# A change to a kernel

A Trainium2 kernel in raw Bass. Each change is traced through the code before it is run; then its result is given, and at the end why.

## The inputs

The reference program's inputs, by name, type and shape:

~~~text
x: float32 [16, 256, 256]
ctx_1024: float32 [16, 256, 256]
g_xattn: float32 [1]
g_ffn: float32 [1]
L0_xattn_W_kv: float32 [512, 256]
L0_xattn_b_kv: float32 [512]
L0_xattn_W_out: float32 [256, 256]
L0_xattn_b_out: float32 [256]
L0_ffn_gate_w: float32 [8, 256]
L0_ffn_w1: float32 [8, 256, 1024]
L0_ffn_w2: float32 [8, 1024, 256]
~~~

## The kernel

This version passes the check below. Parts that the changes do not touch are left out, as marked.

~~~python
from contextlib import ExitStack
import concourse.bass as bass
from concourse import mybir
def flamingo_gated_block_kernel(nc, x, ctx_in, g_xattn, g_ffn, W_kv, b_kv, W_out, b_out, gate_w, w1, w2, out):
    fp32 = mybir.dt.float32
    bf16 = mybir.dt.bfloat16
    f32r = mybir.dt.float32r
    u32 = mybir.dt.uint32
    ALU = mybir.AluOpType
    ACT = mybir.ActivationFunctionType
    AX = mybir.AxisListType
    B, T, D = x.shape
    E, _, F = w1.shape
    P = 128
    H = 16
    DK = D // H
    CAP = 2 * T // E
    G = 4
    BG = B // G
    J = T // P
    TG = BG * J
    DC = D // P
    FC = F // P
    PR = BG // 2
    START, EARLY, LATE, FIRST_ROUTING, ROUTING = (11, 11), (12, 11), (12, 13), (9, 8), (4, 12)
    HR = 8
    HV, HP = max(LATE), H - min(ROUTING)
    EPS = 1e-5
    Q = 4
    FQ = F // Q
    NT = G * TG
    NE = G * E
    LAG = 3
    XB = 6
    N0 = E + LAG
    R0 = BG * E
    R2 = J * R0
    n1 = NT - N0 + 1
    gl = G - 1
    routing = lambda s: s % TG == 2 and s > TG
    summed = lambda t: 0 < t < N0
    heads = lambda t: (START if t == 0 else FIRST_ROUTING if t == N0 - 1 else EARLY if t < N0 - 1 else
                       ROUTING if routing(t) else LATE)
    Sc_count = lambda t: t + 1 + min(t, N0 - 1)
    quarters = lambda s: [divmod(i, Q) for i in range(3 * s + (s > 0), min(3 * s + 4, Q * E) + (s == N0 - 2))] if s < N0 - 1 else []
    assert 2 * CAP == P and TG == E and BG == 4 and n1 == NE - E - 2
    x_t = x.rearrange("b (j p) c -> (b j) p c", p=P)
    c_t = ctx_in.rearrange("b (j p) c -> (b j) p c", p=P)
    o_t = out.rearrange("b (j p) c -> (b j) p c", p=P)
    out_rows = out.rearrange("b t c -> (b t) c")
    w1_q = w1.rearrange("e (c p) (q f) -> e q p c f", p=P, q=Q)
    w2_d = w2.rearrange("e (f p) d -> e p f d", p=P)
    w1x_d = nc.dram_tensor("w1_parts", [E * Q, P, 2, DC, FQ], fp32).ap()
    xn_d = [nc.dram_tensor(f"xn_scratch{g}", [TG * P, D], fp32).ap() for g in range(G)]
    es = ExitStack()
    with es:
        def sb(name, shape, dt=fp32):
            return es.enter_context(nc.sbuf_tensor(name, shape, dt))
        def sb_overlaid(first, second):
            with nc.sbuf_tensor(*first) as one:
                pass
            return one, sb(*second)
        def sem(name):
            return es.enter_context(nc.semaphore(name))
        def sems(name, k):
            return [sem(f"{name}{i}") for i in range(k)]
        ident = sb("ident", [P, P])
        minus_ident = sb("minus_ident", [P, P], f32r)
        ones_b = sb("ones_b", [3, P], bf16)
        neg_half = sb("neg_half", [P, 2])
        tanh_g = sb("tanh_g", [P, 2])
        gates = sb("gates", [P, 2])
        row_base = sb("row_base", [P, 2, PR])
        wkvT = sb("wkvT", [P, DC, 2 * D])
        woT = sb("woT", [P, DC, D])
        gwT = sb("gwT", [P, DC, E])
        bias_b = sb("bias_b", [3, 3 * D], bf16)
        xt = sb("xt", [P, XB, D])
        ct = sb("ct", [P, 2, D])
        ctT = sb("ctT", [P, DC, P])
        q = sb("q", [P, 2, D])
        kvs = sb("kvs", [P, 2, 2 * D])
        hp1, prod_v = sb_overlaid(("hp1", [P, HV * DK * DK], f32r), ("prod_v", [P, HV * DK * DK], fp32))
        prod_p = sb("prod_p", [P, HP * DK * DK])
        wrow = prod_v[:, 0:6 * D].rearrange("p (a c) -> p a c", c=D)
        bias_row = prod_v[0:1, 6 * D:9 * D]
        gwrow = prod_v[0:E, 9 * D:10 * D]
        bias_pc = prod_p[0:1, :].bitcast(bf16)[:, 0:9 * D].rearrange("o (k n) -> o k n", k=3)
        tree_a = sb("tree_a", [P, HP * DK * 8])
        tree_b = sb("tree_b", [P, HP * DK * 4])
        tree_c = sb("tree_c", [P, HP * DK * 2])
        S = sb("S", [P, H * DK])
        Sc = sb("Sc", [P, H * DK])
        Ex = sb("Ex", [P, H * DK])
        den = sb("den", [P, H])
        co = sb("co", [P, D])
        con = sb("con", [P, D])
        coT = sb("coT", [P, DC, P])
        x2 = sb("x2", [P, 2, D])
        x_junk = sb("x_junk", [P, D])
        x_sum = sb("x_sum", [P, 1])
        sum_max = sb("sum_max", [P, HR])
        x_mean = sb("x_mean", [P, 4])
        x_square = sb("x_square", [P, 1])
        x_shift = sb("x_shift", [P, 1])
        eps = sb("eps", [P, 1])
        exp_warm = sb("exp_warm", [P, 1])
        x2_sum = sb("x2_sum", [P, 1])
        x2_square = sb("x2_square", [P, 1])
        x2_mean = sb("x2_mean", [P, 2])
        x2_shift = sb("x2_shift", [P, 1])
        ve = sb("ve", [P, 2])
        rs = sb("rs", [P, 2, 2])
        xn = sb("xn", [P, 2, D])
        xnT = sb("xnT", [P, DC, P])
        lg = sb("lg", [P, J, BG, E])
        lgs = sb("lgs", [P, J, BG, E])
        pe_ = sb("pe_", [P, J, BG, E])
        gsum = sb("gsum", [P, J * BG])
        pr = sb("pr", [P, J, BG, E])
        work = sb("work", [R2, P])
        top_p = sb("top_p", [R2, CAP])
        top_i = sb("top_i", [R2, CAP], u32)
        top_f = sb("top_f", [R2, CAP])
        late_p = sb("late_p", [R0, CAP])
        late_f = sb("late_f", [R0, CAP])
        earlier = sb("earlier", [R0, CAP])
        id_gap = sb("id_gap", [R0, CAP])
        lists2 = sb("lists2", [R0, 2, 2, CAP])
        spare = sb("spare", [P, 1])
        ids = sb("ids", [P, 2, PR * E], u32)
        gts = sb("gts", [P, 2, PR * E])
        xg = sb("xg", [P, 2, PR, D])
        xin = sb("xin", [P, 2, 2, DC, BG * CAP], f32r)
        hl, hT = sb_overlaid(("hl", [P, 2, FC, BG * CAP], f32r), ("hT", [P, 2, FC, BG * CAP], fp32))
        w1in, w1s = sb_overlaid(("w1in", [P, Q, 2, DC, FQ], fp32), ("w1s", [P, Q, 2, DC, FQ], f32r))
        w2l, w2s = sb_overlaid(("w2l", [P, 2, FC, D], f32r), ("w2s", [P, 2, FC, D], fp32))
        w1raw = sb("w1raw", [P, 2, Q, DC, FQ])
        w2h = sb("w2h", [P, FC, D], f32r)
        hp0, prod_s = sb_overlaid(("hp0", [P, FC, BG * CAP], f32r), ("prod_s", [P, DK * HR * DK], fp32))
        hh = [hp0[:, :, :], hp1[:, 0:FC * BG * CAP].rearrange("p (f n) -> p f n", f=FC)]
        ys = sb("ys", [P, 2, PR, D])
        bank = [es.enter_context(nc.psum_tensor(f"bank{i}", [P, 512], fp32)) for i in range(8)]
        KV, S0, S1, HB, YB, XT = bank[0:2], bank[2], bank[3], bank[4:6], bank[6], bank[7]
        LB = HB + [XT]
        SP = YB[:, 0:HR * DK]
        rest_loaded = sem("rest_loaded")
        setup_loaded, setup_b, gates_loaded, gates_tanh = sem("setup_loaded"), sem("setup_b"), sem("gates_loaded"), sem("gates_tanh")
        ident_ready, consts_ready, base_ready = sem("ident_ready"), sem("consts_ready"), sem("base_ready")
        setup_t, setup_ev = sem("setup_t"), sem("setup_ev")
        bias_rows, bias_step, bias_moved = sem("bias_rows"), sem("bias_step"), sem("bias_moved")
        grec_ready, eps_ready, ve_set, shift_ready = sem("grec_ready"), sem("eps_ready"), sem("ve_set"), sem("shift_ready")
        shift2_ready = sem("shift2_ready")
        x_loaded, c_loaded = sems("x_loaded", XB), sems("c_loaded", 2)
        ctT_psum, ctT_ready, kv_psum, kvs_ready = sem("ctT_psum"), sem("ctT_ready"), sem("kv_psum"), sem("kvs_ready")
# ... lines 156 to 160 left out
        Sv_done, Sp_done, mx_done, Sc_ready, E_ready, den_done, rden_done = (
            sem("Sv_done"), sem("Sp_done"), sem("mx_done"), sem("Sc_ready"), sem("E_ready"), sem("den_done"), sem("rden_done"))
        cov_done, cop_done, con_ready = sem("cov_done"), sem("cop_done"), sem("con_ready")
# ... lines 164 to 183 left out
        def _(sp):
            def load_x(t):
                if t >= XB:
                    sp.wait_ge(x2_ready, t - XB + 1)
                sp.dma_start(xt[:, t % XB, :], x_t[t]).then_inc(x_loaded[t % XB], 16)
            def load_c(t):
                if t >= 2:
                    sp.wait_ge(ctT_psum, t - 1)
                sp.dma_start(ct[:, t % 2, :], c_t[t]).then_inc(c_loaded[t % 2], 16)
            def store_x2(t):
                sp.wait_ge(x2_ready, t + 1)
                sp.dma_start(o_t[t], x2[:, t % 2, :]).then_inc(x2_stored[t % 2], 16)
            def store_xn(t):
                sp.wait_ge(xn_ready, t + 1)
                sp.dma_start(xn_d[t // TG][P * (t % TG):P * (t % TG) + P, :], xn[:, t % 2, :]).then_inc(xn_stored[t % 2], 16)
            def load_w1(n, k):
                if n > 0:
                    sp.wait_ge(h_psum, Q * (n - 1) + k + 1)
                sp.dma_start(w1in[:, k], w1x_d[Q * (n % E) + k]).then_inc(w1_loaded[k], 16)
            def load_raw(e, k):
                if e > 1:
                    sp.wait_ge(low_psum, Q * (e - 2) + k + 1)
                sp.dma_start(w1raw[:, e % 2, k], w1_q[e, k]).then_inc(raw_loaded[e % 2][k], 16)
            def store_parts(e, k):
                sp.wait_ge(low_made, Q * e + k + 1)
                sp.dma_start(w1x_d[Q * e + k], w1s[:, k].bitcast(fp32)).then_inc(parts_stored[k], 16)
            def load_w2(n):
                if n >= 2:
                    sp.wait_ge(y_psum, 2 * (n - 1))
                sp.dma_start(w2s[:, n % 2, :, :], w2_d[n % E]).then_inc(w2_loaded[n % 2], 16)
# ... lines 214 to 236 left out
            for s in range(NT):
                n = s - N0
                if s + 3 < NT:
                    load_c(s + 3)
                if s == N0 - 1:
                    for k in range(Q):
                        sp.wait_ge(parts_stored[k], 16 * E)
# ... lines 244 to 247 left out
                if s + 4 < NT:
                    load_x(s + 4)
                for e, k in quarters(s)[0:1]:
                    store_parts(e, k)
                    if e + 2 < E:
                        load_raw(e + 2, k)
                if 2 <= s <= NT + 1:
                    store_xn(s - 2)
                for e, k in quarters(s)[1:]:
                    store_parts(e, k)
                    if e + 2 < E:
# ... lines 259 to 283 left out
        def _(pool):
# ... lines 285 to 300 left out
            def rsqrt(n):
                if n < NT:
                    pool.wait_ge(vex_ready, n + 1)
                if n >= 4:
                    pool.wait_ge(ve_ready, n - 3)
                if n >= 2:
                    pool.wait_ge(q_ready, min(n - 1, NT))
                if n >= 6:
                    pool.wait_ge(xn_ready, n - 5)
                pool.tensor_tensor(rs[:, n % 2, :], ve[:, :], neg_half[:, :], ALU.pow).then_inc(rs_ready, 1)
            def scores(t):
                hk = heads(t)[0]
                qi = q[:, t % 2, :].rearrange("p (h d) -> p h d", d=DK)[:, hk:H, :]
                Kv = kvs[:, t % 2, 0:D].rearrange("p (t d) -> p t d", d=DK)
                pool.wait_ge(q_ready, t + 1)
                pool.wait_ge(kvs_ready, t + 1)
                if t > 0:
                    pool.wait_ge(Sc_ready, Sc_count(t - 1))
                share(H - hk, Kv, qi, S[:, hk * DK:H * DK], 2 * t, Sp_done, 1 if t == 0 else t + 2 if routing(t) else None)
            def values(t):
                hc = heads(t)[1]
                Vv = kvs[:, t % 2, D:2 * D].rearrange("p (d t) -> p d t", t=DK)
                Ev = Ex[:, :].rearrange("p (h t) -> p h t", t=DK)[:, hc:H, :]
                pool.wait_ge(E_ready, t + 1)
                if t > 0:
                    pool.wait_ge(con_ready, t)
                share(H - hc, Vv, Ev, co[:, hc * DK:H * DK], 2 * t + 1, cop_done)
            def gather(n):
                g, e = n // E, n % E
                if e == 0:
                    pool.wait_ge(ids_ready, 2 * (g + 1))
                    for stored in xn_stored:
                        pool.wait_ge(stored, 16 * (TG // 2) * (g + 1))
                if n >= 2:
                    pool.wait_ge(xt_psum, n - 1)
                for p in range(PR):
                    pool.indirect_dma_start(out=xg[:, n % 2, p, :], out_offset=None, in_=xn_d[g][:, :],
                                            in_offset=bass.IndirectOffsetOnAxis(ap=ids[:, g % 2, p * E + e:p * E + e + 1], axis=0)
                                            ).then_inc(xg_loaded[n % 2][p], 16)
            def add_rows(n):
                g, e = n // E, n % E
                if e == 0:
                    for stored in x2_stored:
                        pool.wait_ge(stored, 16 * (TG // 2) * (g + 1))
                for p in range(PR):
                    pool.wait_ge(y_ready, 2 * n + p + 1)
                    if n > 0:
                        pool.wait_ge(added[p], 16 * n)
                    pool.indirect_dma_start(out=out_rows[:, :],
                                            out_offset=bass.IndirectOffsetOnAxis(ap=ids[:, g % 2, p * E + e:p * E + e + 1], axis=0),
                                            in_=ys[:, n % 2, p, :], in_offset=None, element_offset=g * TG * P * D,
                                            compute_op=ALU.add).then_inc(added[p], 16)
            def rows_in(s):
                m = s - E - 1
                if m >= 0 and m % E != 0 and m < NE:
                    gather(m)
            def first_rows_in(s):
                m = s - E - 2
                if m >= 0 and m % E == 0 and m < NE:
                    gather(m)
            def rows_out(s):
                if 0 <= s - N0 - 2 < NE:
                    add_rows(s - N0 - 2)
            pool.memset(neg_half[:, :], -0.5).then_inc(consts_ready, 1)
            pool.memset(ident[:, :], 0.0).then_inc(ident_ready, 1)
# ... lines 366 to 380 left out
            for s in range(NT):
                scores(s)
                if not routing(s):
                    rsqrt(s + 2)
                rows_out(s)
                first_rows_in(s)
                if not routing(s):
                    rows_in(s)
                values(s)
                if routing(s):
                    rows_in(s)
            rsqrt(NT + 2)
# ... lines 393 to 406 left out
        def _(dve):
            def wait_apart(sem, value):
                dve.wait_ge(sem, value)
                dve.memset(spare[:, :], 0.0)
            def products(heads, in0, in1, dst, n, done):
                full = [P, heads, DK, DK]
                in0, in1 = in0.unsqueeze(1).broadcast_to(full), in1.unsqueeze(2).broadcast_to(full)
                pv = prod_v[:, 0:heads * DK * DK].rearrange("p (h a b) -> p h a b", a=DK, b=DK)
                dve.tensor_tensor(pv, in0, in1, ALU.mult).then_inc(prodv_s, 1)
                dve.wait_ge(prodv_s, n + 1)
                dve.tensor_reduce(dst, prod_v[:, 0:heads * DK * DK].rearrange("p (r b) -> p r b", b=DK), axis=AX.X, op=ALU.add).then_inc(done, 1)
            def summed_products(t, half):
# ... lines 419 to 423 left out
                if half == 0:
                    dve.wait_ge(kv_psum, t + 1)
                    dve.wait_ge(q_ready, t + 1)
                    if t > 1:
                        dve.wait_ge(sums_psum, t - 1)
                else:
                    dve.wait_ge(kvs_ready, t + 1)
                dve.tensor_tensor(pv, Kp, qi, ALU.mult).then_inc(prods_ready, 1)
            def residual(t):
                dve.wait_ge(wo_psum, t + 1)
                if t >= 2:
                    dve.wait_ge(x2_stored[t % 2], 16 * (t // 2))
                dve.scalar_tensor_tensor(x2[:, t % 2, :], S0[:, 0:D], tanh_g[:, 0:1], xt[:, t % XB, :],
                                         ALU.mult, ALU.add).then_inc(x2_ready, 1)
            def tile(t):
# ... lines 439 to 442 left out
                Vp = kvp[:, D:2 * D].rearrange("p (d t) -> p d t", t=DK)
                h0 = HR if summed(t) else 0
                qi = q[:, t % 2, :].rearrange("p (h d) -> p h d", d=DK)[:, h0:hk, :]
                Ev = Ex[:, :].rearrange("p (h t) -> p h t", t=DK)
                dve.wait_ge(kvs_ready, t + 1)
                dve.wait_ge(q_ready, t + 1)
                products(hk - h0, Kp, qi, S[:, h0 * DK:hk * DK], 2 * t, Sv_done)
                if summed(t + 1):
                    summed_products(t + 1, 0)
                if routing(t):
                    choose_tokens(t // TG - 1)
                if t > 0:
                    dve.wait_ge(E_ready, t)
                Sv = S[:, :].rearrange("p (h t) -> p h t", t=DK)
                Sd = Sc[:, :].rearrange("p (h t) -> p h t", t=DK)
                if summed(t):
                    dve.wait_ge(sums_psum, t)
                    Sm = SP.rearrange("p (h t) -> p h t", t=DK)
                    dve.reduce_max(sum_max[:, :], Sm, AX.X).then_inc(mx_done, 1)
                    dve.wait_ge(mx_done, Sc_count(t) - 1)
                    dve.tensor_tensor(Sd[:, 0:HR], Sm, sum_max[:, :].unsqueeze(2).broadcast_to([P, HR, DK]),
                                      ALU.subtract).then_inc(Sc_ready, 1)
                dve.wait_ge(Sp_done, t + 1)
                dve.wait_ge(Sv_done, t + 1)
                dve.reduce_max(row_max[:, h0:H], Sv[:, h0:H], AX.X).then_inc(mx_done, 1)
                dve.wait_ge(mx_done, Sc_count(t))
                dve.tensor_tensor(Sd[:, h0:H], Sv[:, h0:H], row_max[:, h0:H].unsqueeze(2).broadcast_to([P, H - h0, DK]),
                                  ALU.subtract).then_inc(Sc_ready, 1)
                if summed(t + 1):
                    summed_products(t + 1, 1)
                if t > 0:
                    residual(t - 1)
                if routing(t):
                    routes(t // TG - 1)
                dve.wait_ge(E_ready, t + 1)
                dve.tensor_reduce(den[:, :], Ev, axis=AX.X, op=ALU.add).then_inc(den_done, 1)
                products(hc, Vp, Ev[:, 0:hc, :], co[:, 0:hc * DK], 2 * t + 1, cov_done)
                if 0 <= t - N0 + 1:
                    low_tokens(t - N0 + 1)
                if routing(t + 1):
                    gate_start(t // TG - 1)
                dve.wait_ge(den_done, t + 1)
                dve.reciprocal(row_rec, den[:, :]).then_inc(rden_done, 1)
# ... lines 486 to 490 left out
                dve.tensor_tensor(con[:, :].rearrange("p (h d) -> p h d", d=DK), co[:, :].rearrange("p (h d) -> p h d", d=DK),
                                  row_rec.unsqueeze(2).broadcast_to([P, H, DK]), ALU.mult).then_inc(con_ready, 1)
            v8 = lambda m: m[:, :, :, :].rearrange("p j b e -> p (j b) e")
            gmx, grec = KV[1][:, 2 * H:2 * H + J * BG], KV[1][:, 3 * H:3 * H + J * BG]
            bc = lambda m: m.unsqueeze(2).broadcast_to([P, J * BG, E])
            def gate_start(g):
                dve.wait_ge(lg_ready, TG * (g + 1))
                dve.reduce_max(gmx, v8(lg), AX.X).then_inc(gstep, 1)
                dve.wait_ge(gstep, 3 * g + 1)
                dve.tensor_tensor(v8(lgs), v8(lg), bc(gmx), ALU.subtract).then_inc(gstep, 1)
            def gate_probs(g):
                dve.wait_ge(gexp_ready, g + 1)
                dve.reduce_sum(gsum[:, :], v8(pe_), AX.X).then_inc(gstep, 1)
                dve.wait_ge(gstep, 3 * g + 3)
                dve.reciprocal(grec, gsum[:, :]).then_inc(grec_ready, 1)
                dve.wait_ge(grec_ready, g + 1)
                dve.tensor_tensor(v8(pr), v8(pe_), bc(grec), ALU.mult).then_inc(pr_ready, 1)
            def take_probs(g):
                dve.wait_ge(prT_psum, g + 1)
                dve.tensor_copy(work[:, :], XT[0:R2, 0:P]).then_inc(work_ready, 1)
                wait_apart(work_ready, g + 1)
                if g > 0:
                    dve.wait_ge(route_psum, g)
            def top_rounds(g, rounds):
                for r in rounds:
                    n = g * (CAP // 8) + r
                    eight = slice(8 * r, 8 * r + 8)
                    dve.max(top_p[:, eight], work[:, :]).then_inc(found8, 1)
                    wait_apart(found8, n + 1)
                    if r < CAP // 8 - 1:
                        dve.max_index(top_i[:, eight], top_p[:, eight], work[:, :])
                        dve.match_replace(work[:, :], top_p[:, eight], work[:, :], -1.0).then_inc(round_done, 1)
                    else:
                        dve.max_index(top_i[:, eight], top_p[:, eight], work[:, :]).then_inc(round_done, 1)
                    wait_apart(round_done, n + 1)
            def lists_out(g):
                twice = lambda m: m.unsqueeze(1).broadcast_to([R0, 2, CAP])
                backward = lambda m: m[:, ::-1]
                dve.tensor_copy(top_f[:, :], top_i[:, :]).then_inc(index_cast, 1)
                dve.tensor_copy(late_p[:, :], top_p[R0:R2, :]).then_inc(late_moved, 1)
# ... lines 531 to 542 left out
            def choose_tokens(g):
                take_probs(g)
                top_rounds(g, range(CAP // 8))
                lists_out(g)
# ... lines 547 to 560 left out
            def low_tokens(n):
                dve.wait_ge(xh_ready, n + 1)
                dve.tensor_tensor(xin[:, n % 2, 1].rearrange("p c n -> p (c n)"), XT[:, :],
                                  xin[:, n % 2, 0].rearrange("p c n -> p (c n)").bitcast(fp32), ALU.subtract).then_inc(xin_ready, 1)
# ... lines 565 to 603 left out
            for t in range(NT):
                tile(t)
                if routing(t + 1):
                    gate_probs(t // TG - 1)
            residual(NT - 1)
            low_tokens(n1)
# ... lines 610 to 620 left out
        def _(act):
            def copy(dst, src, done):
                act.activation(dst, src, ACT.Copy).then_inc(done, 1)
            def take_ctT(t):
                act.wait_ge(ctT_psum, t + 1)
                copy(ctT[:, :, :].rearrange("p c t -> p (c t)"), S0[:, 0:D], ctT_ready)
            def take_kv(t):
                act.wait_ge(kv_psum, t + 1)
                if summed(t):
                    act.wait_ge(prods_ready, 2 * t - 1)
                if t >= 2:
                    act.wait_ge(cop_done, t - 1)
                copy(kvs[:, t % 2, :], KV[t % 2][:, :], kvs_ready)
            def exponentials(t):
                act.wait_ge(Sc_ready, Sc_count(t))
                if t > 0:
                    act.wait_ge(cov_done, t)
                    act.wait_ge(cop_done, t)
                act.activation(Ex[:, :], Sc[:, :], ACT.Exp, scale=DK ** -0.5).then_inc(E_ready, 1)
            def take_coT(t):
                act.wait_ge(coT_psum, t + 1)
                copy(coT[:, :, :].rearrange("p c t -> p (c t)"), S1[:, 0:D], coT_ready)
            def x_stats(t):
                act.wait_ge(x_loaded[t % XB], 16 * (t // XB) + 16)
                act.activation(x_junk[:, :], xt[:, t % XB, :], ACT.Copy, accum_out=x_sum[:, :]).then_inc(x_step, 1)
                act.wait_ge(x_step, 3 * t + 1)
                act.activation(x_mean[:, t % 4:t % 4 + 1], x_sum[:, :], ACT.Copy, scale=-1.0 / D).then_inc(x_step, 1)
                act.wait_ge(x_step, 3 * t + 2)
                act.activation(x_junk[:, :], xt[:, t % XB, :], ACT.Square, bias=x_mean[:, t % 4:t % 4 + 1],
                               accum_out=x_square[:, :]).then_inc(x_step, 1)
                act.wait_ge(x_step, 3 * t + 3)
                if t > 0:
                    act.wait_ge(rs_ready, t)
                act.activation(ve[:, 0:1], x_square[:, :], ACT.Identity, bias=eps[:, :], scale=1.0 / D).then_inc(vex_ready, 1)
            def x2_stats(t):
                act.wait_ge(x2_ready, t + 1)
                act.activation(x_junk[:, :], x2[:, t % 2, :], ACT.Copy, accum_out=x2_sum[:, :]).then_inc(x2_step, 1)
                act.wait_ge(x2_step, 3 * t + 1)
                act.activation(x2_mean[:, t % 2:t % 2 + 1], x2_sum[:, :], ACT.Copy, scale=-1.0 / D).then_inc(x2_step, 1)
                act.wait_ge(x2_step, 3 * t + 2)
                act.activation(x_junk[:, :], x2[:, t % 2, :], ACT.Square, bias=x2_mean[:, t % 2:t % 2 + 1],
                               accum_out=x2_square[:, :]).then_inc(x2_step, 1)
                act.wait_ge(x2_step, 3 * t + 3)
                act.wait_ge(rs_ready, t + 4)
                act.activation(ve[:, 1:2], x2_square[:, :], ACT.Identity, bias=eps[:, :], scale=1.0 / D).then_inc(ve_ready, 1)
            def make_q(t):
                act.wait_ge(rs_ready, t + 1)
                act.activation(x_shift[:, :], x_mean[:, t % 4:t % 4 + 1], ACT.Copy, scale=rs[:, t % 2, 0:1]).then_inc(shift_ready, 1)
                act.wait_ge(shift_ready, t + 1)
                if t >= 2:
                    act.wait_ge(Sv_done, t - 1)
                    act.wait_ge(Sp_done, t - 1)
                act.activation(q[:, t % 2, :], xt[:, t % XB, :], ACT.Identity, bias=x_shift[:, :], scale=rs[:, t % 2, 0:1]).then_inc(q_ready, 1)
            def make_xn(t):
                act.wait_ge(rs_ready, t + 5)
                act.activation(x2_shift[:, :], x2_mean[:, t % 2:t % 2 + 1], ACT.Copy, scale=rs[:, t % 2, 1:2]).then_inc(shift2_ready, 1)
                act.wait_ge(shift2_ready, t + 1)
                if t >= 2:
                    act.wait_ge(xnT_psum, t - 1)
                    act.wait_ge(xn_stored[t % 2], 16 * (t // 2))
                act.activation(xn[:, t % 2, :], x2[:, t % 2, :], ACT.Identity, bias=x2_shift[:, :], scale=rs[:, t % 2, 1:2]).then_inc(xn_ready, 1)
            def take_xnT(t):
                act.wait_ge(xnT_psum, t + 1)
                copy(xnT[:, :, :].rearrange("p c t -> p (c t)"), S1[:, 0:D], xnT_ready)
            def take_logits(t):
                act.wait_ge(lg_psum, t + 1)
                i = t % TG
                copy(lg[:, i % J, i // J, :], S1[:, D:D + E], lg_ready)
            def gate_exp(g):
                act.wait_ge(gstep, 3 * g + 2)
                act.activation(pe_[:, :, :, :].rearrange("p j b e -> p (j b e)"),
                               lgs[:, :, :, :].rearrange("p j b e -> p (j b e)"), ACT.Exp).then_inc(gexp_ready, 1)
            def take_xh(n):
                act.wait_ge(xt_psum, n + 1)
                copy(xin[:, n % 2, 0].rearrange("p c n -> p (c n)"), XT[:, :], xh_ready)
            def gelu(n, k):
                act.wait_ge(h_psum, Q * n + k + 1)
                act.activation(hT[:, n % 2, 2 * k:2 * k + 2, :].rearrange("p f n -> p (f n)"), HB[k % 2][:, :], ACT.Gelu).then_inc(h_ready, 1)
            def take_y(n):
                g, e = n // E, n % E
                act.wait_ge(y_psum, 2 * n + 2)
                if e == 0:
                    act.wait_ge(gts_ready, 2 * (g + 1))
                for p in range(PR):
                    if n >= 2:
                        act.wait_ge(added[p], 16 * (n - 1))
                    act.activation(ys[:, n % 2, p, :], YB[:, D * p:D * (p + 1)], ACT.Copy,
                                   scale=gts[:, g % 2, p * E + e:p * E + e + 1]).then_inc(y_ready, 1)
            def make_high(e, k):
                act.wait_ge(raw_loaded[e % 2][k], 16 * (e // 2 + 1))
                if e > 0:
                    act.wait_ge(parts_stored[k], 16 * e)
                copy(w1s[:, k, 0], w1raw[:, e % 2, k], high_made)
            def take_low(e, k):
                act.wait_ge(low_psum, Q * e + k + 1)
                copy(w1s[:, k, 1], LB[(Q * e + k) % 3][:, :].rearrange("p (c f) -> p c f", c=DC), low_made)
            for a in range(DC):
                rows = W_kv[2 * P * a:2 * P * (a + 1), :].rearrange("(n two) c -> two n c", two=2)
                for kv in range(2):
                    act.dma_start(wrow[:, 2 * kv + a, :], rows[kv]).then_inc(setup_loaded, 16)
            take_ctT(0)
            for c in range(DC):
                act.wait_ge(setup_t, c + 1)
                src = bank[4 + 2 * c]
                act.activation(wkvT[:, c, 0:D], src[:, 0:D], ACT.Copy)
                act.activation(wkvT[:, c, D:2 * D].rearrange("p (d t) -> p t d", t=H),
                               src[:, D:2 * D].rearrange("p (t d) -> p t d", d=DK), ACT.Copy).then_inc(setup_ev, 1)
            for c in range(DC):
                act.wait_ge(setup_t, DC + c + 1)
                src = bank[5 + 2 * c]
                act.activation(woT[:, c, :], src[:, 0:D], ACT.Copy)
                act.activation(gwT[:, c, :], src[:, D:D + E], ACT.Copy).then_inc(setup_ev, 1)
            act.wait_ge(gates_loaded, 2 * 16)
            act.activation(tanh_g[:, :], gates[:, :], ACT.Tanh).then_inc(gates_tanh, 1)
            act.wait_ge(eps_ready, 1)
            act.wait_ge(ve_set, 1)
            x_stats(0)
            take_kv(0)
            make_q(0)
            take_ctT(1)
            x_stats(1)
            x_stats(2)
            make_q(1)
            for s in range(N0 - 1):
                parts = quarters(s)
                if s > 0:
                    take_coT(s - 1)
                make_high(*parts[0])
                make_high(*parts[1])
                take_kv(s + 1)
                take_low(*parts[0])
                exponentials(s)
                if s + 2 < N0:
                    make_q(s + 2)
                if s >= 2:
                    make_xn(s - 2)
                take_low(*parts[1])
                for part in parts[2:]:
                    make_high(*part)
                if s >= 1:
                    x2_stats(s - 1)
                x_stats(s + 3)
                if s >= 2:
                    take_xnT(s - 2)
                take_ctT(s + 2)
                for part in parts[2:]:
                    take_low(*part)
                if s >= 2:
                    take_logits(s - 2)
                if routing(s + 1):
                    gate_exp(s // TG - 1)
            for s in range(N0 - 1, NT):
                n = s - N0
                if routing(s):
                    if n >= 0:
                        take_ctT(s + 1)
                        gelu(n, 0)
                        gelu(n, 1)
                    take_coT(s - 1)
                    take_kv(s + 1)
                    make_xn(s - 2)
                    x_stats(s + 3)
                    make_q(s + 1)
                    act.activation(exp_warm[:, :], tanh_g[:, 0:1], ACT.Exp)
                    take_xnT(s - 2)
                    exponentials(s)
                    if n >= 0:
                        gelu(n, 2)
                        gelu(n, 3)
                    take_logits(s - 2)
                    x2_stats(s - 1)
                    if n >= 1:
                        take_y(n - 1)
                    take_xh(n + 1)
                    continue
                if s + 1 < NT:
                    take_ctT(s + 1)
                gelu(n, 0)
                gelu(n, 1)
                take_coT(s - 1)
                act.activation(exp_warm[:, :], tanh_g[:, 0:1], ACT.Exp)
                if s + 1 < NT:
                    take_kv(s + 1)
                exponentials(s)
                take_xh(n + 1)
                make_xn(s - 2)
                if s + 3 < NT:
                    x_stats(s + 3)
                if routing(s + 1):
                    make_q(s + 1)
                take_xnT(s - 2)
                gelu(n, 2)
                gelu(n, 3)
                take_logits(s - 2)
                if routing(s + 1):
                    act.activation(exp_warm[:, :], tanh_g[:, 0:1], ACT.Exp)
                    gate_exp(s // TG - 1)
                elif s + 1 < NT:
                    make_q(s + 1)
                x2_stats(s - 1)
                if n >= 1:
                    take_y(n - 1)
            n = n1 - 1
            gelu(n, 0)
            gelu(n, 1)
            take_coT(NT - 1)
            make_xn(NT - 2)
            take_xh(n + 1)
            take_xnT(NT - 2)
            x2_stats(NT - 1)
            make_xn(NT - 1)
            take_logits(NT - 2)
            take_xnT(NT - 1)
            gelu(n, 2)
            take_logits(NT - 1)
            gate_exp(gl)
            gelu(n, 3)
            take_y(n - 1)
            gelu(n + 1, 0)
            gelu(n + 1, 1)
            take_xh(n + 2)
            gelu(n + 1, 2)
            take_y(n)
            gelu(n + 1, 3)
            gelu(n + 2, 0)
            gelu(n + 2, 1)
            take_y(n + 1)
            take_xh(n + 3)
            gelu(n + 2, 2)
            gelu(n + 2, 3)
            for n in range(NE - E, NE):
                gelu(n, 0)
                gelu(n, 1)
                if n + 1 < NE:
                    take_xh(n + 1)
                gelu(n, 2)
                gelu(n, 3)
                take_y(n - 1)
            take_y(NE - 1)
        @block.tensor
        def _(pe):
            def transposes(dst, src, n):
                for c in range(n):
                    ins = pe.transpose(dst[:, P * c:P * (c + 1)], src[:, P * c:P * (c + 1)], ident[:, :])
                return ins
            def ctx_transposes(t):
                pe.wait_ge(c_loaded[t % 2], 16 * (t // 2) + 16)
                if 2 <= t <= N0:
                    pe.wait_ge(ctT_ready, t)
                    pe.wait_ge(x2_ready, t - 2)
                elif t > N0:
                    pe.wait_ge(x2_ready, t - 2)
                transposes(S0, ct[:, t % 2, :], DC).then_inc(ctT_psum, 1)
            def project_kv(t):
                pe.wait_ge(ctT_ready, t + 1)
                if 2 <= t < N0:
                    pe.wait_ge(con_ready, t - 1)
                elif t >= 2:
                    pe.wait_ge(cov_done, t - 1)
                for c in range(DC):
                    pe.matmul(KV[t % 2][:, :], ctT[:, c, :], wkvT[:, c, :], start=(c == 0), stop=False)
                if t == 0:
                    pe.wait_ge(bias_step, 5)
                    for k in range(3):
                        ins = pe.matmul(KV[0][:, :], ones_b[0:1, :], bias_pc[0:1, k, 0:2 * D], start=False, stop=(k == 2))
                    ins.then_inc(kv_psum, 1)
                    return
                if t == 1:
                    pe.wait_ge(bias_moved, 3 * 16)
                pe.matmul(KV[t % 2][:, :], ones_b[:, :], bias_b[:, 0:2 * D], start=False, stop=True).then_inc(kv_psum, 1)
            def co_transposes(t):
                pe.wait_ge(con_ready, t + 1)
                if t >= 2:
                    pe.wait_ge(lg_ready, t - 1)
                transposes(S1, con[:, :], DC).then_inc(coT_psum, 1)
            def project_out(t):
                pe.wait_ge(coT_ready, t + 1)
                for c in range(DC):
                    pe.matmul(S0[:, 0:D], coT[:, c, :], woT[:, c, :], start=(c == 0), stop=False)
                pe.matmul(S0[:, 0:D], ones_b[:, :], bias_b[:, 2 * D:3 * D], start=False, stop=True).then_inc(wo_psum, 1)
            def xn_transposes(t):
                pe.wait_ge(xn_ready, t + 1)
                if t == NT - 1:
                    pe.wait_ge(lg_ready, t)
                transposes(S1, xn[:, t % 2, :], DC).then_inc(xnT_psum, 1)
            def logits(t):
                pe.wait_ge(xnT_ready, t + 1)
                for c in range(DC):
                    ins = pe.matmul(S1[:, D:D + E], xnT[:, c, :], gwT[:, c, :], start=(c == 0), stop=(c == DC - 1))
                ins.then_inc(lg_psum, 1)
            def prob_transposes(g):
                pe.wait_ge(pr_ready, g + 1)
                pe.wait_ge(xin_ready, E * g if g < gl else n1 + 1)
                pe.transpose(XT[0:R2, 0:P], pr[:, :, :, :].rearrange("p j b e -> p (j b e)"), ident[:, :]).then_inc(prT_psum, 1)
            def route_columns(g):
                pe.wait_ge(lists_ready, 2 * (g + 1))
                pe.wait_ge(xin_ready, E * g)
                for v in range(2):
                    ins = pe.matmul(XT[:, T + R0 * v:T + R0 * (v + 1)], lists2[:, v].rearrange("r b s -> r (b s)"),
                                    ident[0:R0, 0:R0], start=True, stop=True)
                ins.then_inc(route_psum, 1)
            def token_transposes(n):
                if n >= 1:
                    pe.wait_ge(xin_ready, n)
                if n % E == 0:
                    pe.wait_ge(gts_ready, 2 * (n // E + 1))
                if n == NE - E - 1:
                    pe.wait_ge(work_ready, G)
                for p in range(PR):
                    pe.wait_ge(xg_loaded[n % 2][p], 16 * (n // 2 + 1))
                    for c in range(DC):
                        ins = pe.transpose(XT[:, D * c + P * p:D * c + P * (p + 1)], xg[:, n % 2, p, P * c:P * (c + 1)], ident[:, :])
                ins.then_inc(xt_psum, 1)
            def hidden(n, k):
                pe.wait_ge(w1_loaded[k], 16 * (n + 1))
                if k == 0:
                    pe.wait_ge(xin_ready, n + 1)
                if 4 * n + k >= 2:
                    pe.wait_ge(h_ready, 4 * n + k - 1)
                terms = [(c, w, x_) for c in range(DC) for w, x_ in ((0, 0), (0, 1), (1, 0))]
                for f in range(2):
                    for m, (c, w, x_) in enumerate(terms):
                        ins = pe.matmul(HB[k % 2][:, D * f:D * (f + 1)], w1in[:, k, w, c, P * f:P * (f + 1)].bitcast(f32r),
                                        xin[:, n % 2, x_, c, :], start=(m == 0), stop=(m == len(terms) - 1))
                ins.then_inc(h_psum, 1)
            def outputs(n, p):
                last = n >= NE - E
                m = n - (NE - E)
                if p == 0:
                    if last:
                        pe.wait_ge(hl_ready, Q * (m + 1))
                    else:
                        pe.wait_ge(w2_loaded[n % 2], 16 * (n // 2) + 16)
                        pe.wait_ge(h_ready, 4 * n + 4)
                    if n > 0:
                        pe.wait_ge(y_ready, 2 * n)
                cols = slice(P * p, P * (p + 1))
                dst = YB[:, D * p:D * (p + 1)]
                for f in range(FC):
                    if not last:
                        ins = pe.matmul(dst, hT[:, n % 2, f, cols], w2s[:, n % 2, f, :], start=(f == 0), stop=(f == FC - 1))
                        continue
                    if p == 0 and f % (FC // 2) == 0:
                        pe.wait_ge(w2l_ready, 2 * m + f // (FC // 2) + 1)
                    pe.matmul(dst, hh[n % 2][:, f, cols], w2h[:, f, :], start=(f == 0), stop=False)
                    pe.matmul(dst, hh[n % 2][:, f, cols], w2l[:, n % 2, f, :], start=False, stop=False)
                    ins = pe.matmul(dst, hl[:, n % 2, f, cols], w2h[:, f, :], start=False, stop=(f == FC - 1))
                ins.then_inc(y_psum, 1)
            def low_part(e, k):
                pe.wait_ge(high_made, Q * e + k + 1)
                i = Q * e + k
                if i >= 3:
                    pe.wait_ge(low_made, i - 2)
                pe.matmul(LB[i % 3][:, :], ident[:, :], w1raw[:, e % 2, k].rearrange("p c f -> p (c f)"), start=True, stop=False)
                pe.matmul(LB[i % 3][:, :], minus_ident[:, :], w1s[:, k, 0].rearrange("p c f -> p (c f)"),
                          start=False, stop=True).then_inc(low_psum, 1)
            def score_sums(t):
                pe.wait_ge(prods_ready, 2 * t)
                if t > 1:
                    pe.wait_ge(Sc_ready, Sc_count(t - 1))
                for d in range(DK):
                    ins = pe.matmul(SP, ident[:, :], prod_s[:, HR * DK * d:HR * DK * (d + 1)], start=(d == 0), stop=(d == DK - 1))
                ins.then_inc(sums_psum, 1)
            pe.wait_ge(ident_ready, 2)
            ctx_transposes(0)
            pe.wait_ge(setup_loaded, 4 * 16)
            for c in range(DC):
                for a in range(4):
                    ins = pe.transpose(bank[4 + 2 * c][:, P * a:P * (a + 1)], wrow[:, a, P * c:P * (c + 1)], ident[:, :])
                ins.then_inc(setup_t, 1)
            pe.wait_ge(rest_loaded, 3 * 16)
            for c in range(DC):
                cols = slice(P * c, P * (c + 1))
                for a in range(2):
                    pe.transpose(bank[5 + 2 * c][:, P * a:P * (a + 1)], wrow[:, 4 + a, cols], ident[:, :])
                pe.transpose(bank[5 + 2 * c][:, D:D + E], gwrow[:, cols], ident[0:E, 0:E]).then_inc(setup_t, 1)
            pe.wait_ge(setup_ev, DC)
            ctx_transposes(1)
            project_kv(0)
            pe.wait_ge(setup_ev, 2 * DC)
            pe.wait_ge(minus_ready, 1)
            for s in range(N0 - 1):
                parts = quarters(s)
                project_kv(s + 1)
                if s > 0:
                    co_transposes(s - 1)
                low_part(*parts[0])
                if s > 0:
                    project_out(s - 1)
                low_part(*parts[1])
                if s >= 2:
                    xn_transposes(s - 2)
                score_sums(s + 1)
                ctx_transposes(s + 2)
                for part in parts[2:]:
                    low_part(*part)
                if s >= 2:
                    logits(s - 2)
            pe.wait_ge(low_made, Q * E)
            for s in range(N0 - 1, NT):
                n = s - N0
                if n >= 0 and s + 1 < NT:
                    ctx_transposes(s + 1)
                if routing(s):
                    prob_transposes(s // TG - 1)
                if n >= 0:
                    hidden(n, 0)
                    hidden(n, 1)
                co_transposes(s - 1)
                if s + 1 < NT:
                    project_kv(s + 1)
                project_out(s - 1)
                if not routing(s):
                    token_transposes(n + 1)
                if n >= 1:
                    outputs(n - 1, 0)
                xn_transposes(s - 2)
                if n >= 0:
                    hidden(n, 2)
                if routing(s):
                    route_columns(s // TG - 1)
                if n >= 0:
                    hidden(n, 3)
                logits(s - 2)
                if n >= 1:
                    outputs(n - 1, 1)
                if routing(s):
                    token_transposes(n + 1)
            n = n1 - 1
            hidden(n, 0)
            hidden(n, 1)
            co_transposes(NT - 1)
            token_transposes(n + 1)
            project_out(NT - 1)
            xn_transposes(NT - 2)
            hidden(n, 2)
            logits(NT - 2)
            outputs(n - 1, 0)
            xn_transposes(NT - 1)
            logits(NT - 1)
            outputs(n - 1, 1)
            hidden(n, 3)
            prob_transposes(gl)
            hidden(n + 1, 0)
            hidden(n + 1, 1)
            token_transposes(n + 2)
            outputs(n, 0)
            outputs(n, 1)
            hidden(n + 1, 2)
            hidden(n + 1, 3)
            route_columns(gl)
            hidden(n + 2, 0)
            hidden(n + 2, 1)
            outputs(n + 1, 0)
            outputs(n + 1, 1)
            token_transposes(n + 3)
            hidden(n + 2, 2)
            hidden(n + 2, 3)
            for n in range(NE - E, NE):
                hidden(n, 0)
                hidden(n, 1)
                if n + 1 < NE:
                    token_transposes(n + 1)
                outputs(n - 1, 0)
                hidden(n, 2)
                hidden(n, 3)
                outputs(n - 1, 1)
            outputs(NE - 1, 0)
            outputs(NE - 1, 1)
_INS = ['x', 'ctx_1024', 'g_xattn', 'g_ffn', 'L0_xattn_W_kv', 'L0_xattn_b_kv', 'L0_xattn_W_out', 'L0_xattn_b_out',
        'L0_ffn_gate_w', 'L0_ffn_w1', 'L0_ffn_w2']
_OUTS = [((16, 256, 256), 'float32')]
def kernel(**inputs):
    import numpy as _np
    import concourse.bacc as _bacc
    from concourse import mybir as _mybir
    from concourse.bass_utils import run_bass_kernel_spmd as _run
    nc = _bacc.Bacc("TRN2", target_bir_lowering=False, num_devices=1)
    arrays, args = {}, []
    for name in _INS:
        a = _np.ascontiguousarray(inputs[name])
        arrays[f"in_{name}_dram"] = a
        args.append(nc.dram_tensor(f"in_{name}_dram", a.shape, _mybir.dt.from_np(a.dtype), kind="ExternalInput").ap())
    for i, (shape, dtype) in enumerate(_OUTS):
        dt = _mybir.dt.from_np(_np.dtype(dtype))
        args.append(nc.dram_tensor(f"out_{i}_dram", shape, dt, kind="ExternalOutput").ap())
    flamingo_gated_block_kernel(nc, *args)
    r = _run(nc, [arrays], core_ids=[0])
    got = tuple(r.results[0][f"out_{i}_dram"] for i in range(len(_OUTS)))
    return got[0]
~~~

## The check

Each version is built for the chip and then run in the instruction-level simulator with its race detector on. The run must end, and the outputs must be finite and agree with the reference within bounds. A version can fail by a data race, a semaphore race, a deadlock, NaN or inf, wrong values, a read of memory that it has not written, or a refusal by the build. The simulator fills memory that was never written with NaN and refuses most reads of bytes that still belong to an earlier tile.

## Change 1, to the kernel above

~~~diff
--- before.py
+++ after.py
@@ -22,7 +22,7 @@
     DC = D // P
     FC = F // P
     PR = BG // 2
-    START, EARLY, LATE, FIRST_ROUTING, ROUTING = (11, 11), (12, 11), (12, 13), (9, 8), (4, 12)
+    START, EARLY, LATE, FIRST_ROUTING, ROUTING = (11, 11), (12, 11), (12, 13), (4, 11), (4, 12)
     HR = 8
     HV, HP = max(LATE), H - min(ROUTING)
     EPS = 1e-5
@@ -38,11 +38,11 @@
     n1 = NT - N0 + 1
     gl = G - 1
     routing = lambda s: s % TG == 2 and s > TG
-    summed = lambda t: 0 < t < N0
+    summed = lambda t: 0 < t < N0 - 1
     heads = lambda t: (START if t == 0 else FIRST_ROUTING if t == N0 - 1 else EARLY if t < N0 - 1 else
                        ROUTING if routing(t) else LATE)
-    Sc_count = lambda t: t + 1 + min(t, N0 - 1)
-    quarters = lambda s: [divmod(i, Q) for i in range(3 * s + (s > 0), min(3 * s + 4, Q * E) + (s == N0 - 2))] if s < N0 - 1 else []
+    Sc_count = lambda t: t + 1 + min(t, N0 - 2)
+    quarters = lambda s: [divmod(i, Q) for i in range(3 * s + min(s, 2), 3 * s + 3 + min(s + 1, 2))] if s < N0 - 1 else []
     assert 2 * CAP == P and TG == E and BG == 4 and n1 == NE - E - 2
     x_t = x.rearrange("b (j p) c -> (b j) p c", p=P)
     c_t = ctx_in.rearrange("b (j p) c -> (b j) p c", p=P)
@@ -757,18 +757,18 @@
                 take_low(*parts[1])
                 for part in parts[2:]:
                     make_high(*part)
+                if s >= 2:
+                    take_xnT(s - 2)
                 if s >= 1:
                     x2_stats(s - 1)
                 x_stats(s + 3)
                 if s >= 2:
-                    take_xnT(s - 2)
+                    take_logits(s - 2)
                 take_ctT(s + 2)
+                if routing(s + 1):
+                    gate_exp(s // TG - 1)
                 for part in parts[2:]:
                     take_low(*part)
-                if s >= 2:
-                    take_logits(s - 2)
-                if routing(s + 1):
-                    gate_exp(s // TG - 1)
             for s in range(N0 - 1, NT):
                 n = s - N0
                 if routing(s):
@@ -873,7 +873,7 @@
                 transposes(S0, ct[:, t % 2, :], DC).then_inc(ctT_psum, 1)
             def project_kv(t):
                 pe.wait_ge(ctT_ready, t + 1)
-                if 2 <= t < N0:
+                if 2 <= t < N0 - 1:
                     pe.wait_ge(con_ready, t - 1)
                 elif t >= 2:
                     pe.wait_ge(cov_done, t - 1)
@@ -1010,12 +1010,13 @@
                 low_part(*parts[1])
                 if s >= 2:
                     xn_transposes(s - 2)
-                score_sums(s + 1)
+                if summed(s + 1):
+                    score_sums(s + 1)
                 ctx_transposes(s + 2)
+                if s >= 2:
+                    logits(s - 2)
                 for part in parts[2:]:
                     low_part(*part)
-                if s >= 2:
-                    logits(s - 2)
             pe.wait_ge(low_made, Q * E)
             for s in range(N0 - 1, NT):
                 n = s - N0
~~~

### Trace

1. Hunks, in order.
 - Constants: FIRST_ROUTING becomes (4, 11). It sets the head split of tile N0-1 and touches S, co, prod_v, prod_p.
 - `summed` now ends before N0-1. `Sc_count` saturates at N0-2. `quarters` is redistributed over the steps (w1raw, w1s, LB banks 4, 5, 7).
 - ACT early loop: `take_xnT` and `take_logits` move earlier, and `gate_exp` moves ahead of the last `take_low` (bank 3, lg, pe_).
 - `project_kv`: the range that waits on `con_ready` shrinks by one tile (KV banks 0 and 1).
 - PE early loop: `score_sums` becomes conditional, and `logits` moves before the last `low_part`.

2. Numbers. B=16, T=256, D=256, E=8, so TG=8, NT=32, N0=11 and DK=16. The early loops run s=0..9. `routing` holds at 10, 18 and 26.

3. Do the new head counts fit? heads(10) = (4, 11). The pool takes 16-4 = 12 score heads, and HP = 16-min(ROUTING) = 12. DVE takes 4 score heads and 11 value heads, and HV = 13. With `summed(10)` false, h0 = 0, so the DVE slice is 0:4 and the pool's 4:16. All 16 heads are covered. The sizes hold.

4. Do the score counts agree? `Sc_ready` rises once in tile 0 and twice in each of tiles 1..9, giving 19 after tile 9. Sc_count(9) = 9+1+9 = 19. Tile 10 adds one, and Sc_count(10) = 20. `mx_done` follows the same steps; in a summed tile the first wait is Sc_count(t)-1, as before. `prods_ready` ends at 18, and score_sums(9) waits for 18. take_kv(10) no longer waits for products, and none are made for tile 10. The guard `if summed(s + 1):` drops the call at s=9. Counts are consistent.

5. Does `quarters` cover 0..31 once?
 - s=0: range(0, 4). s=1: range(4, 8). s=2: range(8, 11). s=9: range(29, 32).
 - Each end, 3s+3+min(s+1,2), is the next start, so the 32 parts are covered once.
 - At s=1 there are four parts. For i=7, `pe.wait_ge(low_made, i - 2)` asks for 5, which ACT reaches with take_low of part 4 before making part 7.
 - make_high for part 8 needs `parts_stored[0]` at 32, from the store of part 4. SP issues that in s=1, as the first of that step's stores.
 - load_raw(2, 0) is issued after the store of part 0, at s=0.
 No cycle appears in the printed lines.

6. Can the reordering of ACT and PE deadlock? Take s=5.
 - PE runs xn_transposes(3), score_sums(6), ctx_transposes(7), logits(3), low_part of the third part.
 - ACT runs make_high of that part, take_xnT(3), x2_stats(4), x_stats(8), take_logits(3), take_ctT(7), take_low.
 - ctx_transposes(7) needs x2_ready 5, from residual(4) in tile 5, and ctT_ready 7, from the previous ACT step. logits(3) needs only xnT_ready 4, made earlier in the same ACT step. The third low_part finds its high part already made.
 - At s=9, gate_exp(0) needs gstep 2. gate_start(0) runs in tile 9 after exponentials(9) and needs lg_ready 8, which take_logits(7) has given just before it on ACT.
 This closes without a cycle.

7. Does bank 3 stay ordered? logits waits `xnT_ready`, so its write follows ACT's read of the transposes. The next co_transposes(t) waits `lg_ready` at t-1, so it follows the logits copy. Ordered.

8. Now the removed wait in project_kv. It was `if 2 <= t < N0:` with con_ready t-1; it is now `2 <= t < N0 - 1`, and otherwise `pe.wait_ge(cov_done, t - 1)`. The one tile whose branch changes is t=10. project_kv(10) writes all of KV[0], the bank tile 8 used. Previously it waited for con_ready 9, tile 8's final multiply. Now it waits for cov_done 9, tile 8's value reduction.

9. What does DVE still do in tile 8 after cov_done 9? It runs `dve.wait_ge(den_done, t + 1)`, `dve.reciprocal(row_rec, den[:, :]).then_inc(rden_done, 1)`, then the multiply reading `row_rec` that raises `con_ready`. Where is row_rec? Its definition falls in the omitted head of `tile`. The printed SBUF list has sum_max and den but no row_max or row_rec. The sibling scratch is `gmx, grec = KV[1][:, 2 * H:...]` and `KV[1][:, 3 * H:...]`, which leaves columns 0:2H vacant, room for two [P, H] vectors. Banks 2 to 7 are written by PE during an early tile, and the other KV bank takes the next projection. So the printed lines point to KV[t % 2], whose K half is dead once the score products finish. The old con_ready wait fits exactly that.

10. Does another wait still order tile 8's row_rec before project_kv(10)? In the main loop, co_transposes(s-1) precedes project_kv(s+1), and its con_ready wait covers the bank; that is why cov_done suffices from t=11. project_kv(10) is issued in the early loop at s=9, and there it comes first, before co_transposes(8). The last con wait on PE is co_transposes(7), con_ready 8. Its own ctT_ready 11 comes from take_ctT(10) on ACT at s=8, before take_coT(8). score_sums(9) at s=8 needs the second half of tile 8's products for tile 9, which precedes the values. x2_stats(7) needs residual(7), also before the values. logits(6) and the low parts depend on older tiles. None implies con_ready 9.

11. Follow that opening. Once cov_done reaches 9, PE may begin `pe.matmul(KV[t % 2][:, :], ...)` on bank 0, while DVE writes row_rec there and then reads it for `con`. No semaphore separates them. The Trainium skill's PSUM page says a TensorE write and a VectorE access to the same bank and quadrant at once is a collision that the hardware does not arbitrate, and that ordering must be kept by bank. Disjoint columns would not help, and here the matmul covers all 512 columns anyway.

12. Remaining q and kvs hazards: make_q(10) waits Sv_done and Sp_done at 9; take_kv(10) waits cop_done 9. Both still protect their buffers. gmx and grec in KV[1] are kept ahead of project_kv(11) by prob_transposes(0), which waits pr_ready 1 first.

13. Weighing. Counts, shapes and reordered queues hold on the printed lines. The one open access is project_kv(10) against tile 8's reciprocal and final multiply in bank 0, left unordered by the narrowed range. The remaining doubt is the unprinted row_rec definition. Wrong context values could follow from the same overlap, but the unordered access is met first. The forecast is a data race on PSUM bank 0.

Verdict before the run: it fails with a data race (chance of passing: 13 in 100).

### Result

The version failed with a data race.

~~~text
PsumBankConflict: PSUM bank conflict (core 0): PE WRITE(bank0) and the earlier DVE WRITE(bank0) both use PSUM bank 0, partitions 0-31, and nothing orders them: the earlier instruction is DVE instruction #132 and engine PE is only synchronized with DVE instructions through #131.
Prior Instruction I-2560 : DVE Reciprocal wait:S[den_done]>=9 out=[dt.float32@bank0_set+16:[[512, 128], [1, 16]]] in=[dt.float32@den_set:[[16, 128], [1, 16]]]  update:S[rden_done]++1
Current Instruction I-6416 :  PE Matmult wait:S[cov_done]>=9 out=[dt.float32@bank0_set:[[512, 128], [1, 512]]] in=[dt.float32@wkvT_set:[[1024, 128], [1, 512]], dt.float32@ctT_set:[[256, 128], [1, 128]]] start_tensor_calc=True stop_tensor_calc=False tile_size=(128, 128) tile_position=(0, 0) 
~~~

## Trying a fix

Steps 8 to 11 already found it. The prior instruction, I-2560, is tile 8's DVE Reciprocal with `den_done` at least 9, writing 16 columns at `bank0_set+16`. The current one, I-6416, is `project_kv(10)` with `cov_done` at least 9. The repair must restore `con_ready` 9 there.

~~~diff
--- before.py
+++ after.py
@@ -874,5 +874,5 @@
             def project_kv(t):
                 pe.wait_ge(ctT_ready, t + 1)
-                if 2 <= t < N0 - 1:
+                if 2 <= t < N0:
                     pe.wait_ge(con_ready, t - 1)
                 elif t >= 2:
~~~

`project_kv(10)` again waits for `con_ready` 9, which follows tile 8's reciprocal and its final multiply, the last reader of that scratch. Tile 8 needs nothing queued behind this projection, so no cycle arises. From tile 11 on, `co_transposes` with its own `con_ready` wait comes first. Counts and the reordered queues recount cleanly; the remaining risk is a fault in left-out lines that the race hid, which is modest. Chance of passing: 88 in 100.

The patched version passed the check.

The pass confirms that waiting for `con_ready` 9 closes the fault and that no second fault stood behind it in this check; the patched version was not run on a chip. The patch cures the fault. It gives up one hunk of the change, and with it the overlap of project_kv(10) with tile 8's reciprocal and multiply. Issuing `co_transposes(s - 1)` before `project_kv(s + 1)` at s=9 would likely serve too, untried.

## Why change 1 failed

The rule is in the Trainium skill's PSUM page: accesses by two engines to one bank and quadrant must be ordered, whichever columns they use. Before the change, `if 2 <= t < N0:` kept project_kv(10) on the `con_ready` wait, and the later tiles have that wait from `co_transposes(s - 1)`.

On a chip an overlap raises an error, and colliding writes are mostly dropped; a matmul landing between reciprocal and multiply would likely spoil `row_rec`. Not run on a chip.

The trace in hindsight. The forecast was right. Steps 8 to 11 decided it: the changed branch for t=10, DVE's work after `cov_done` 9, and the issue order at s=9. The recounts hold: Sc_count(9) = 19, Sc_count(10) = 20, `prods_ready` 18, and `quarters(9)` takes range(29, 32). The patched version passed with all of these left as the change made them.

Step 9 rested on a left-out definition and inferred that `row_rec` lies in the tile's own KV bank, within columns 0:2H; the run bore this out. The later multiply's read in the same bank is not named by the message.

To carry over. When a loop bound that selects a wait is moved, take the one iteration that changes branch and check whether the weaker semaphore comes after the last use of that PSUM bank, scratch vectors included. Check also whether the wait that made the weaker branch safe elsewhere is issued before that iteration's write.
